# A change to a kernel

A Trainium2 kernel in Tile for eight cores. Each change is traced through the code before it is run; then its result is given, and at the end why.

## The inputs

From the reference program:

~~~python
kernel_name = 'mk_adaln_d1_jaxref_r4_600426'
_drawn_inputs = setup_float32
def setup_float32(seed: int=0):
    np.random.seed(seed)
    _w = jnp.asarray
    def _L0_attn_setup():
        import jax, jax.numpy as jnp
        import numpy as np
        D_MODEL = 256
        N_HEADS = 16
        D_HEAD = 64
        B, S = (8, 256)
        EPS = 1.1920929e-07
        key = jax.random.key(0)
        k1, k2, k3 = jax.random.split(key, 3)
        x = jax.random.normal(k1, (B, S, D_MODEL), dtype=jnp.float32)
        W_qkv = jax.random.normal(k2, (3 * N_HEADS * D_HEAD, D_MODEL), dtype=jnp.float32) * 0.02
        b_qkv = jnp.zeros((3 * N_HEADS * D_HEAD,), dtype=jnp.float32)
        W_o = jax.random.normal(k3, (D_MODEL, N_HEADS * D_HEAD), dtype=jnp.float32) * 0.02
        b_o = jnp.zeros((D_MODEL,), dtype=jnp.float32)
        return {'x': x, 'W_qkv': W_qkv, 'b_qkv': b_qkv, 'W_o': W_o, 'b_o': b_o}
    _L0_attn_in = _L0_attn_setup()
    def _L0_ffn_setup():
        import jax, jax.numpy as jnp
        import numpy as np
        B, S, D, H, E = (8, 512, 256, 1024, 16)
        key = jax.random.key(0)
        ks = jax.random.split(key, 4)
        sd = 1.0 / np.sqrt(D).astype(np.float32)
        sh = 1.0 / np.sqrt(H).astype(np.float32)
        return {'x': jax.random.normal(ks[0], (B, S, D), jnp.float32), 'Wg': jax.random.normal(ks[1], (D, E), jnp.float32) * sd, 'bg': jnp.zeros((E,), jnp.float32), 'W1': jax.random.normal(ks[2], (E, D, H), jnp.float32) * sd, 'b1': jnp.zeros((E, H), jnp.float32), 'W2': jax.random.normal(ks[3], (E, H, D), jnp.float32) * sh, 'b2': jnp.zeros((E, D), jnp.float32)}
    _L0_ffn_in = _L0_ffn_setup()
    _L0_c = _w((lambda *s: np.random.randn(*s).astype(np.float32) * 0.05)(4, 256))
    _L0_wmod = _w((lambda *s: np.random.randn(*s).astype(np.float32) * 0.05)(256, 6 * 256) * 256 ** (-0.5))
    _d = {'L0_attn_x': _L0_attn_in['x'], 'L0_attn_W_qkv': _L0_attn_in['W_qkv'], 'L0_attn_b_qkv': _L0_attn_in['b_qkv'], 'L0_attn_W_o': _L0_attn_in['W_o'], 'L0_attn_b_o': _L0_attn_in['b_o'], 'L0_ffn_Wg': _L0_ffn_in['Wg'], 'L0_ffn_bg': _L0_ffn_in['bg'], 'L0_ffn_W1': _L0_ffn_in['W1'], 'L0_ffn_b1': _L0_ffn_in['b1'], 'L0_ffn_W2': _L0_ffn_in['W2'], 'L0_ffn_b2': _L0_ffn_in['b2'], 'L0_c': _L0_c, 'L0_wmod': _L0_wmod}
    _x0 = _d['L0_attn_x']
    _d['L0_attn_x'] = jax.random.normal(jax.random.fold_in(jax.random.key(0), 1), (4, 1024, 256), dtype=_x0.dtype)
    del _x0
    return _d
def setup_float32(seed=0):
    import zlib
    import numpy as np
    out = dict(_drawn_inputs(seed))
    spreads = {'L0_attn_b_qkv': (0.0, 0.333),
     'L0_attn_b_o': (0.0, 0.296),
     'L0_ffn_bg': (0.0, 0.501),
     'L0_ffn_b1': (0.0, 0.8),
     'L0_ffn_b2': (0.0, 0.8)}
    factors = {'L0_attn_W_qkv': 4.907}
    for name, (base, spread) in spreads.items():
        noise = np.random.default_rng([zlib.crc32(name.encode()), seed]).standard_normal(out[name].shape)
        drawn = base * np.exp(spread * noise) if base else spread * noise
        out[name] = jnp.asarray(drawn.astype(out[name].dtype))
    for name, factor in factors.items():
        out[name] = (out[name] * factor).astype(out[name].dtype)
    return out
def setup_inputs():
    return {k: jnp.asarray(v).astype(jnp.bfloat16) for k, v in setup_float32(0).items()}
~~~

## The kernel

This version passes the check below.

~~~python
from contextlib import ExitStack
import ml_dtypes
import numpy as np
import concourse.bass as bass
from concourse import mybir
BF = mybir.dt.bfloat16
F32 = mybir.dt.float32
I32 = mybir.dt.int32
ALU = mybir.AluOpType
ACTF = mybir.ActivationFunctionType
AX = mybir.AxisListType
GROUPS = [list(range(8))]
BIG = -1.0e30
def input_shard_spec():
    all8 = ("core_a", "core_b", "hbm")
    return {
        "L0_attn_x": (("core_a", "core_b"), None, None),
        "L0_attn_W_qkv": ("hbm", None),
        "L0_attn_b_qkv": ("hbm",),
        "L0_ffn_W1": (all8, None, None),
        "L0_ffn_b1": (all8, None),
        "L0_ffn_W2": (all8, None, None),
        "L0_ffn_b2": (all8, None),
    }
def const_bf16():
    c = np.zeros((128, 1024), np.float32)
    k = np.arange(128)
    c[:, 0:128] = np.eye(128)
    for p in range(128):
        for half in range(2):
            r = half * 64 + (p % 64)
            c[p, 128 + half * 128 : 256 + half * 128] = k > r
            c[p, 384 + half * 128 + r] = BIG
    c[:, 640:768] = 1.0
    c[:, 768:896] = k[:, None] < k[None, :]
    c[:, 896:1024] = k[None, :]
    return c.astype(ml_dtypes.bfloat16)
CF_ID, CF_RE, CF_E, CF_R32, CF_R64, CF_BASE, CF_S, CF_R512, CF_N = 0, 128, 144, 208, 272, 336, 400, 402, 914
def const_f32():
    c = np.zeros((128, CF_N), np.float32)
    c[:, CF_ID : CF_ID + 128] = np.eye(128)
    c[:, CF_RE : CF_RE + 16] = 16 - np.arange(16)
    c[:, CF_E : CF_E + 64] = np.tile(np.arange(16) * 256.0, 4)
    c[:, CF_R32 : CF_R32 + 64] = np.tile(np.arange(32) != 0, 2)
    c[:, CF_R64 : CF_R64 + 64] = np.tile(np.arange(16) != 0, 4)
    tt = np.arange(32)
    c[:, CF_BASE : CF_BASE + 64] = np.tile(((tt % 8) * 4 + tt // 8) * 128.0, 2)
    p = np.arange(128)
    c[:, CF_S] = p
    c[:, CF_S + 1] = p + 128
    c[:, CF_R512 : CF_R512 + 512] = np.tile(np.arange(32) != 0, 16)
    return c
def kernel(tc, ins, outs):
    with ExitStack() as st:
        build(tc, ins, outs, st)
def build(tc, ins, outs, st):
    nc = tc.nc
    V, A, P, G, S = nc.vector, nc.scalar, nc.tensor, nc.gpsimd, nc.sync
    out = outs[0]
    x, Wqkv, bqkv = ins["L0_attn_x"], ins["L0_attn_W_qkv"], ins["L0_attn_b_qkv"]
    Wo, bo = ins["L0_attn_W_o"], ins["L0_attn_b_o"]
    Wg, bg = ins["L0_ffn_Wg"], ins["L0_ffn_bg"]
    W1, b1, W2, b2 = ins["L0_ffn_W1"], ins["L0_ffn_b1"], ins["L0_ffn_W2"], ins["L0_ffn_b2"]
    cin, wmod = ins["L0_c"], ins["L0_wmod"]
    cb_d = nc.inline_tensor(const_bf16())
    cf_d = nc.inline_tensor(const_f32())
    cst = st.enter_context(tc.sbuf_pool(name="cst", bufs=1))
    wk = st.enter_context(tc.sbuf_pool(name="wk", bufs=3))
    pep = st.enter_context(tc.sbuf_pool(name="pep", bufs=10))
    ps = st.enter_context(tc.psum_pool(name="ps", bufs=3))
    pz = st.enter_context(tc.psum_pool(name="pz", bufs=2))
    slots = {
        "hT": "s1", "zall": "s1", "x_sb": "s2", "x1": "s2", "y": "s3", "y2": "s3", "sq": "s4", "xg": "s4",
        "rr": "s5", "sbr": "s5", "h2f": "s5", "wm": "s6", "yT": "s6", "wq": "s7", "woT": "s7", "wT": "s8",
        "cal": "s8", "wo": "s9", "tf": "s9", "qT0": "q0", "qT1": "q1", "qT2": "q2", "qT3": "q3", "kT0": "k0",
        "kT1": "k1", "kT2": "k2", "kT3": "k3", "h2": "q0", "hs": "q1", "hg": "q2", "hgT": "q3", "ysb": "k0",
        "yg": "k1", "fo": "k2", "ct": "k3", "vv": "vv", "h1": "vv", "zT0": "z0", "pin": "z0",
    }
    def T(shape, dt, name):
        return cst.tile(shape, dt, name=name, tag=slots.get(name, name))
    def PS(shape, dt, name):
        return ps.tile(shape, dt, name=name, tag="s")
    def PZ(shape, dt, name):
        return pz.tile(shape, dt, name=name, tag="z")
    c_sb = T([4, 256], BF, "c_sb")
    A.dma_start(out=c_sb[:], in_=cin[:, :])
    x_sb = T([128, 8, 256], BF, "x_sb")
    xv = x[0].rearrange("(t p) d -> p t d", p=128)
    for q in range(4):
        S.dma_start(out=x_sb[:, 2 * q : 2 * q + 2], in_=xv[:, 2 * q : 2 * q + 2])
    cb = T([128, 1024], BF, "cb")
    A.dma_start(out=cb[:], in_=cb_d[:, :])
    wm = T([128, 2, 1536], BF, "wm")
    wmv = wmod[:, :].rearrange("(k p) n -> p k n", p=128)
    A.dma_start(out=wm[:, :, 0:512], in_=wmv[:, :, 0:512])
    wq = T([128, 3, 4, 256], BF, "wq")
    wqv = Wqkv[:, :].rearrange("(b p j) d -> j p b d", p=128, j=3)
    for j in range(3):
        S.dma_start(out=wq[:, j], in_=wqv[j])
    brow = T([1, 1536], BF, "brow")
    A.dma_start(out=brow[:], in_=bqkv[:].unsqueeze(0))
    cf = T([128, CF_N], F32, "cf")
    S.dma_start(out=cf[:], in_=cf_d[:, :])
    S.dma_start(out=wm[:, :, 512:1536], in_=wmv[:, :, 512:1536])
    wo = T([128, 2, 1024], BF, "wo")
    S.dma_start(out=wo[:], in_=Wo[:, :].rearrange("(k p) f -> p k f", p=128))
    wgb = T([128, 2, 16], BF, "wgb")
    S.dma_start(out=wgb[:], in_=Wg[:, :].rearrange("(k p) e -> p k e", p=128))
    bgb = T([128, 16], BF, "bgb")
    S.dma_start(out=bgb[:], in_=bg[:].unsqueeze(0).to_broadcast([128, 16]))
    bob = T([128, 256], BF, "bob")
    S.dma_start(out=bob[:], in_=bo[:].unsqueeze(0).to_broadcast([128, 256]))
    b1r = T([16, 128], BF, "b1r")
    S.dma_start(out=b1r[:], in_=b1[:, :].rearrange("e (m p) -> (e m) p", p=128))
    b2b = T([128, 2, 256], BF, "b2b")
    S.dma_start(out=b2b[:], in_=b2[:, :].unsqueeze(0).to_broadcast([128, 2, 256]))
    w1 = T([128, 2, 2, 1024], BF, "w1")
    w2 = T([128, 2, 8, 256], BF, "w2")
    for e in range(2):
        S.dma_start(out=w1[:, e], in_=W1[e].rearrange("(k p) h -> p k h", p=128))
        S.dma_start(out=w2[:, e], in_=W2[e].rearrange("(m p) d -> p m d", p=128))
    idb = cb[:, 0:128]
    mskA = cb[:, 128:384].rearrange("p (h k) -> p h k", h=2)
    mskB = cb[:, 384:640].rearrange("p (h k) -> p h k", h=2)
    oneb, trib, iorow = cb[:, 640:768], cb[:, 768:896], cb[:, 896:1024]
    idf = cf[:, CF_ID : CF_ID + 128]
    eps5 = T([128, 2], F32, "eps5")
    V.memset(eps5[:, 0:1], 1e-5)
    V.memset(eps5[:, 1:2], 1.1920929e-07)
    A.preload_act_table_set("natural_log_exp_and_others")
    pidv = V.partition_id()
    pc = PZ([128, 2, 4], BF, "pc")
    for k in range(2):
        P.transpose(pc[:, k], c_sb[:, k * 128 : k * 128 + 128], idb[0:4, 0:4])
    sg = T([128, 3, 8], F32, "sg")
    pcv = pc[:].rearrange("p k b -> p (k b)")
    A.activation(out=sg[:, 0], in_=pcv, func=ACTF.Exp, scale=-1.0)
    V.tensor_scalar_add(out=sg[:, 0], in0=sg[:, 0], scalar1=1.0)
    V.reciprocal(out=sg[:, 1], in_=sg[:, 0])
    V.tensor_mul(out=sg[:, 2], in0=sg[:, 1], in1=pcv)
    sT = T([128, 3, 2, 4], BF, "sT")
    sTv = sT[:].rearrange("p s k b -> p s (k b)")
    V.tensor_copy(out=sTv[:, 0], in_=sg[:, 2])
    V.tensor_sub(out=sg[:, 0], in0=sg[:, 2], in1=sTv[:, 0])
    V.tensor_copy(out=sTv[:, 1], in_=sg[:, 0])
    V.tensor_sub(out=sg[:, 1], in0=sg[:, 0], in1=sTv[:, 1])
    V.tensor_copy(out=sTv[:, 2], in_=sg[:, 1])
    modT = T([128, 12, 4], F32, "modT")
    def mod_part(c0, c1):
        pm = PZ([128, 8, 12], F32, "pm")
        for c in range(c0, c1):
            for k in range(2):
                P.matmul(
                    pm[:, c - c0], lhsT=wm[:, k, c * 128 : c * 128 + 128], rhs=sT[:, :, k],
                    start=(k == 0), stop=(k == 1),
                )
        V.tensor_reduce(
            out=modT[:, c0:c1], in_=pm[:, 0 : c1 - c0].rearrange("p c (s b) -> p c b s", s=3), axis=AX.X, op=ALU.add
        )
    mod_part(0, 4)
    mo = T([128, 4], F32, "mo")
    V.tensor_copy(out=mo[:].unsqueeze(2), in_=modT[:, 0:4, bass.ds(pidv // 2, 1)])
    V.tensor_scalar_add(out=mo[:, 2:4], in0=mo[:, 2:4], scalar1=1.0)
    bs = T([128, 8, 6], F32, "bs")
    mv = T([128, 8, 2], F32, "mv")
    rs = T([128, 8], F32, "rs")
    y = T([128, 8, 256], BF, "y")
    hT = T([128, 2, 1024], F32, "hT")
    sq = T([128, 2, 1024], BF, "sq")
    hn = T([128, 2, 1024], BF, "hn")
    rr = T([128, 1024], F32, "rr")
    for hf in range(2):
        t0 = hf * 4
        for t in range(t0, t0 + 4):
            V.bn_stats(out=bs[:, t], in_=x_sb[:, t])
            V.bn_aggr(out=mv[:, t], in_=bs[:, t])
        A.activation(out=rs[:, t0 : t0 + 4], in_=mv[:, t0 : t0 + 4, 1], func=ACTF.Ln, bias=eps5[:, 0:1])
        A.activation(out=rs[:, t0 : t0 + 4], in_=rs[:, t0 : t0 + 4], func=ACTF.Exp, scale=-0.5)
        for t in range(t0, t0 + 4):
            V.tensor_scalar(
                out=y[:, t], in0=x_sb[:, t], scalar1=mv[:, t, 0:1], scalar2=rs[:, t : t + 1],
                op0=ALU.subtract, op1=ALU.mult,
            )
        cs = slice(hf * 512, hf * 512 + 512)
        py = PS([128, 2, 4, 128], BF, "py")
        for k in range(2):
            for t in range(4):
                P.transpose(py[:, k, t], y[:, t0 + t, k * 128 : k * 128 + 128], idb)
        for k in range(2):
            src = py[:, k].rearrange("p t q -> p (t q)")
            if k == 0:
                V.tensor_scalar(
                    out=hT[:, k, cs], in0=src, scalar1=mo[:, 2 + k : 3 + k], scalar2=mo[:, k : k + 1],
                    op0=ALU.mult, op1=ALU.add,
                )
                A.activation(out=sq[:, k, cs], in_=hT[:, k, cs], func=ACTF.Square)
            else:
                A.activation(
                    out=hT[:, k, cs], in_=src, func=ACTF.Identity, scale=mo[:, 2 + k : 3 + k], bias=mo[:, k : k + 1]
                )
                G.tensor_mul(out=sq[:, k, cs], in0=hT[:, k, cs], in1=hT[:, k, cs])
        pr = PZ([128, 512], F32, "pr")
        for k in range(2):
            P.matmul(pr[:], lhsT=oneb, rhs=sq[:, k, cs], start=(k == 0), stop=(k == 1))
        A.activation(out=rr[:, cs], in_=pr[:], func=ACTF.Ln, scale=1.0 / 256, bias=eps5[:, 1:2])
        A.activation(out=rr[:, cs], in_=rr[:, cs], func=ACTF.Exp, scale=-0.5)
        for k in range(2):
            eng = V if k == 0 else G
            eng.tensor_mul(out=hn[:, k, cs], in0=hT[:, k, cs], in1=rr[:, cs])
    wT = T([128, 3, 2, 512], BF, "wT")
    def w_transpose(j):
        pw = PS([128, 2, 512], BF, "pw")
        for k in range(2):
            for b in range(4):
                P.transpose(pw[:, k, b * 128 : b * 128 + 128], wq[:, j, b, k * 128 : k * 128 + 128], idb)
        A.copy(out=wT[:, j], in_=pw[:])
    for j in range(3):
        w_transpose(j)
    pb = PS([128, 520], F32, "pb")
    bv3 = brow[:].rearrange("o (f j) -> o j f", j=3)
    P.matmul(pb[:, 0:512], lhsT=oneb[0:1, :], rhs=bv3[:, 2], start=True, stop=True)
    for j in range(2):
        for b in range(4):
            P.matmul(
                pb[:, 512 + j * 4 + b : 513 + j * 4 + b], lhsT=bv3[:, j, b * 128 : b * 128 + 128],
                rhs=oneb[0:1, 0:1], start=True, stop=True,
            )
    bvb = T([128, 520], F32, "bvb")
    V.tensor_copy(out=bvb[:], in_=pb[:])
    qT = [T([128, 1024], BF, f"qT{p}") for p in range(4)]
    kT = [T([128, 1024], BF, f"kT{p}") for p in range(4)]
    vv = T([128, 8, 512], BF, "vv")
    def proj_qk(p, j, h):
        dst = (qT, kT)[j][p]
        pq = PZ([128, 512], F32, "pq")
        for k in range(2):
            P.matmul(
                pq[:], lhsT=wT[:, j, k, p * 128 : p * 128 + 128], rhs=hn[:, k, h * 512 : h * 512 + 512],
                start=(k == 0), stop=(k == 1),
            )
        bcol = bvb[:, 512 + j * 4 + p : 513 + j * 4 + p]
        if j == 0:
            A.activation(out=dst[:, h * 512 : h * 512 + 512], in_=pq[:], func=ACTF.Identity, bias=bcol)
        else:
            V.tensor_scalar_add(out=dst[:, h * 512 : h * 512 + 512], in0=pq[:], scalar1=bcol)
    def proj_v(t):
        pv = PZ([128, 512], F32, "pv")
        for k in range(2):
            P.matmul(
                pv[:], lhsT=hn[:, k, t * 128 : t * 128 + 128], rhs=wT[:, 2, k], start=(k == 0), stop=(k == 1),
            )
        V.tensor_tensor(out=vv[:, t], in0=pv[:], in1=bvb[:, 0:512], op=ALU.add)
    zT = [T([128, 1024], BF, f"zT{p}") for p in range(4)]
    zall = T([128, 4, 8, 128], BF, "zall")
    def exchange(dst, src, pattern, kind="rearrange"):
        with tc.collective(replica_groups=GROUPS, shared_outs=[dst], sems=1) as cc:
            inc = cc.remote_dma_broadcast_einops(dst, src, remote_sem=cc.sems[0], **{kind: pattern})
            cc.wait_inc(cc.sems[0], inc, acquire=[dst])
    xo8 = T([128, 8, 256], BF, "xo8")
    exchange(xo8[:], x_sb[:], "R p S f -> S p R f")
    class Pair:
        def __init__(self, p):
            self.p = p
            self.sm = wk.tile([128, 8, 2], F32, name="sm")
            self.rc = wk.tile([128, 8, 2], F32, name="rc")
            self.vs = wk.tile([128, 8, 2, 64], BF, name="vs")
            self.pes = []
        def scores(self, i):
            p = self.p
            N = 1024 - 128 * i
            nm = wk.tile([128, 2], F32, name="nm")
            pe = pep.tile([128, 2, 1024], BF, name="pe", tag="pe")
            self.pes.append(pe)
            if i < 4:
                ap = [PS([128, 1024], F32, "st")[:, 0:N] for _ in range(2)]
            else:
                s2 = PS([128, 2, 512], F32, "st2")
                ap = [s2[:, h, 0:N] for h in range(2)]
            ks = slice(i * 128, i * 128 + 128)
            for m in range(2):
                for h in range(2):
                    hs = slice(h * 64, h * 64 + 64)
                    P.matmul(
                        ap[h][:, m * 64 : m * 64 + 64], lhsT=mskA[hs, m], rhs=mskB[hs, m, m * 64 : m * 64 + 64],
                        start=(m == 0), stop=False, skip_group_check=True,
                    )
            for c0 in range(0, N, 512):
                c1 = min(N, c0 + 512)
                for h in range(2):
                    hs = slice(h * 64, h * 64 + 64)
                    P.matmul(
                        ap[h][:, c0:c1], lhsT=kT[p][hs, ks], rhs=qT[p][hs, i * 128 + c0 : i * 128 + c1],
                        start=(c0 > 0), stop=True, skip_group_check=True,
                    )
            if i < 4:
                for h in range(2):
                    V.tensor_reduce(out=nm[:, h : h + 1], in_=ap[h], axis=AX.X, op=ALU.max, negate=True)
            else:
                V.tensor_reduce(out=nm[:], in_=s2[:, :, 0:N], axis=AX.X, op=ALU.max, negate=True)
            for h in range(2):
                A.activation(
                    out=pe[:, h, 0:N], in_=ap[h], func=ACTF.Exp, bias=nm[:, h : h + 1],
                    accum_out=self.sm[:, i, h : h + 1],
                )
        def scale_v(self, i0, i1):
            n, p = i1 - i0, self.p
            V.reciprocal(out=self.rc[:, i0:i1], in_=self.sm[:, i0:i1])
            G.tensor_mul(
                out=self.vs[:, i0:i1],
                in0=vv[:, i0:i1, p * 128 : p * 128 + 128].rearrange("p i (h d) -> p i h d", h=2),
                in1=self.rc[:, i0:i1].unsqueeze(3).to_broadcast([128, n, 2, 64]),
            )
        def pv(self, half, i0, i1):
            q0 = half * 512
            last = 3 if half == 0 else 7
            if i0 == 0:
                self.zp = PZ([128, 512], F32, "zp")
            for i in range(i0, i1):
                a = max(q0, i * 128)
                for h in range(2):
                    P.matmul(
                        self.zp[h * 64 : h * 64 + 64, a - q0 : 512], lhsT=self.vs[:, i, h],
                        rhs=self.pes[i][:, h, a - i * 128 : q0 + 512 - i * 128],
                        start=(i == 0), stop=(i == last), skip_group_check=True,
                    )
            if i1 == last + 1:
                V.tensor_copy(out=zT[self.p][:, q0 : q0 + 512], in_=self.zp[:])
        def send(self):
            p = self.p
            exchange(zall[:, p], zT[p][:].rearrange("p (s q) -> p s q", s=8), "R p S q -> S p R q")
    prev = None
    def attn(p):
        nonlocal prev
        c = Pair(p)
        c.scores(0)
        if prev is not None:
            prev.pv(1, 4, 8)
            prev.send()
        c.scores(1)
        if p == 0:
            for t in range(4):
                proj_v(t)
        if p < 3:
            for j in range(2):
                c.scores(2 + j)
                for h in range(2):
                    proj_qk(p + 1, j, h)
        else:
            c.scores(2)
            c.scores(3)
        c.scale_v(0, 4)
        c.scores(4)
        c.pv(0, 0, 4)
        c.scores(5)
        if p == 0:
            for t in range(4, 8):
                proj_v(t)
        c.scores(6)
        c.pv(1, 0, 4)
        c.scores(7)
        c.scale_v(4, 8)
        prev = c
    for j in range(2):
        for h in range(2):
            proj_qk(0, j, h)
    attn(0)
    mod_part(4, 12)
    mr = T([128, 4, 4, 2], F32, "mr")
    mt = T([128, 3, 8], F32, "mt")
    mch = lambda v: modT[:, 2 * v : 2 * v + 2, :].rearrange("p k b -> p b k")
    for slot, vsrc in ((0, 2), (3, 5)):
        m3 = mt[:].rearrange("p s (b k) -> p s b k", k=2)
        V.tensor_scalar(out=m3[:, 0], in0=mch(vsrc), scalar1=0.0, scalar2=None, op0=ALU.is_ge)
        V.tensor_scalar_max(out=m3[:, 1], in0=mch(vsrc), scalar1=0.25)
        V.tensor_scalar_min(out=m3[:, 2], in0=mch(vsrc), scalar1=-0.25)
        V.tensor_sub(out=m3[:, 1], in0=m3[:, 1], in1=m3[:, 2])
        V.tensor_mul(out=m3[:, 1], in0=m3[:, 1], in1=m3[:, 0])
        V.tensor_add(out=mr[:, slot], in0=m3[:, 1], in1=m3[:, 2])
    V.tensor_scalar_add(out=mr[:, 1], in0=mch(4), scalar1=1.0)
    V.tensor_copy(out=mr[:, 2], in_=mch(3))
    pmr = PZ([32, 128], F32, "pmr")
    P.transpose(pmr[:], mr[:].rearrange("p v b k -> p (v b k)"), idf)
    mrow = T([32, 128], F32, "mrow")
    V.tensor_copy(out=mrow[:], in_=pmr[:])
    mod_d = nc.dram_tensor("mod_d", [32, 128], F32)
    S.dma_start(out=mod_d[:, :], in_=mrow[:])
    bc = T([128, 4, 4, 256], F32, "bc")
    S.dma_start(
        out=bc[:].rearrange("p v b d -> p (v b d)"),
        in_=mod_d[:, :].rearrange("a b -> (a b)").unsqueeze(0).to_broadcast([128, 4096]),
    )
    wgf = T([128, 2, 16], F32, "wgf")
    V.tensor_copy(out=wgf[:], in_=wgb[:])
    wgm = T([128, 4, 2, 16], F32, "wgm")
    sbr = T([128, 4, 2, 128], F32, "sbr")
    G.tensor_copy(out=sbr[:], in_=mr[:, 2].unsqueeze(3).to_broadcast([128, 4, 2, 128]))
    pcs = PZ([128, 4, 16], F32, "pcs")
    for b in range(4):
        for k in range(2):
            V.tensor_scalar_mul(out=wgm[:, b, k], in0=wgf[:, k], scalar1=mr[:, 1, b, k : k + 1])
            P.matmul(pcs[:, b], lhsT=sbr[:, b, k], rhs=wgf[:, k], start=(k == 0), stop=(k == 1))
    lc = T([128, 4, 16], F32, "lc")
    V.tensor_add(out=lc[:], in0=pcs[:], in1=bgb[:].unsqueeze(1).to_broadcast([128, 4, 16]))
    woT = T([128, 8, 256], BF, "woT")
    for g in range(2):
        pw = PS([128, 4, 256], BF, "pwo")
        for c in range(4):
            for k in range(2):
                P.transpose(
                    pw[:, c, k * 128 : k * 128 + 128], wo[:, k, (g * 4 + c) * 128 : (g * 4 + c) * 128 + 128], idb
                )
        A.copy(out=woT[:, g * 4 : g * 4 + 4], in_=pw[:])
    pb1 = PZ([128, 16], BF, "pb1")
    P.transpose(pb1[:], b1r[:], idb[0:16, 0:16])
    b1T = T([128, 2, 8], F32, "b1T")
    V.tensor_copy(out=b1T[:], in_=pb1[:].rearrange("p (e m) -> p e m", e=2))
    xg = T([128, 4, 256], F32, "xg")
    G.tensor_mul(out=xg[:], in0=bc[:, 0], in1=bob[:].unsqueeze(1).to_broadcast([128, 4, 256]))
    G.tensor_add(out=xg[:], in0=xg[:], in1=xo8[:].rearrange("p (b h) f -> p b h f", h=2)[:, :, 0])
    for p in range(1, 4):
        attn(p)
    prev.pv(1, 4, 8)
    prev.send()
    pp = [PS([128, 2, 512], F32, f"pp{g}") for g in range(2)]
    for p in range(4):
        for b in range(4):
            for hh in range(2):
                P.matmul(
                    pp[b // 2][:, b % 2, 0:256], lhsT=zall[:, p, 2 * b + hh], rhs=woT[:, hh * 4 + p],
                    start=(p == 0 and hh == 0), stop=(p == 3 and hh == 1),
                )
    x1 = T([128, 4, 256], F32, "x1")
    y2 = T([128, 4, 256], F32, "y2")
    h2f = T([128, 4, 256], F32, "h2f")
    h2 = T([128, 4, 256], BF, "h2")
    bs2 = T([128, 4, 6], F32, "bs2")
    mv2 = T([128, 4, 2], F32, "mv2")
    rs2 = T([128, 4], F32, "rs2")
    yT = T([128, 4, 2, 128], F32, "yT")
    plg = PZ([128, 4, 16], F32, "plg")
    for b in range(4):
        V.tensor_mul(out=x1[:, b], in0=pp[b // 2][:, b % 2, 0:256], in1=bc[:, 0, b])
        V.tensor_add(out=x1[:, b], in0=x1[:, b], in1=xg[:, b])
        V.bn_stats(out=bs2[:, b], in_=x1[:, b])
        V.bn_aggr(out=mv2[:, b], in_=bs2[:, b])
        A.activation(out=rs2[:, b : b + 1], in_=mv2[:, b, 1:2], func=ACTF.Ln, bias=eps5[:, 0:1])
        A.activation(out=rs2[:, b : b + 1], in_=rs2[:, b : b + 1], func=ACTF.Exp, scale=-0.5)
        V.tensor_scalar(
            out=y2[:, b], in0=x1[:, b], scalar1=mv2[:, b, 0:1], scalar2=rs2[:, b : b + 1],
            op0=ALU.subtract, op1=ALU.mult,
        )
        pyt = PZ([128, 2, 128], F32, "pyt")
        for k in range(2):
            P.transpose(pyt[:, k], y2[:, b, k * 128 : k * 128 + 128], idf)
        A.copy(out=yT[:, b], in_=pyt[:])
        for k in range(2):
            P.matmul(plg[:, b], lhsT=yT[:, b, k], rhs=wgm[:, b, k], start=(k == 0), stop=(k == 1))
        G.tensor_mul(out=h2f[:, b], in0=y2[:, b], in1=bc[:, 1, b])
        G.tensor_add(out=h2[:, b], in0=h2f[:, b], in1=bc[:, 2, b])
    bc16 = lambda ap: ap.unsqueeze(2).to_broadcast([128, 4, 16])
    lg = T([128, 4, 16], F32, "lg")
    mx = T([128, 4], F32, "mx")
    k1 = T([128, 4, 16], F32, "k1")
    km = T([128, 4], F32, "km")
    oh = T([128, 4, 16], BF, "oh")
    V.tensor_add(out=lg[:], in0=plg[:], in1=lc[:])
    V.tensor_reduce(out=mx[:], in_=lg[:], axis=AX.X, op=ALU.max)
    V.tensor_tensor(out=k1[:], in0=lg[:], in1=bc16(mx[:]), op=ALU.is_equal)
    V.tensor_mul(out=k1[:], in0=k1[:], in1=cf[:, CF_RE : CF_RE + 16].unsqueeze(1).to_broadcast([128, 4, 16]))
    V.tensor_reduce(out=km[:], in_=k1[:], axis=AX.X, op=ALU.max)
    V.tensor_tensor(out=oh[:], in0=k1[:], in1=bc16(km[:]), op=ALU.is_equal)
    prk = PZ([128, 2, 64], F32, "prk")
    ohv = oh[:].rearrange("p b e -> p (b e)")
    P.matmul(prk[:, 0], lhsT=oneb, rhs=ohv, start=True, stop=True)
    P.matmul(prk[:, 1], lhsT=trib, rhs=ohv, start=True, stop=True)
    co = T([128, 2, 64], F32, "co")
    rk = T([128, 64], F32, "rk")
    V.tensor_copy(out=co[:, 0], in_=prk[:, 0])
    V.tensor_tensor_scan(
        out=co[:, 1], data0=cf[:, CF_R64 : CF_R64 + 64], data1=co[:, 0], initial=0.0, op0=ALU.mult, op1=ALU.add
    )
    V.tensor_sub(out=co[:, 1], in0=co[:, 1], in1=co[:, 0])
    cal = T([128, 8, 128], F32, "cal")
    exchange(cal[:], co[:].rearrange("p a f -> p (a f)"), "R p f -> S p R f", "repeat")
    V.tensor_add(out=rk[:], in0=prk[:, 1], in1=co[:, 1])
    V.tensor_mul(out=k1[:], in0=rk[:].rearrange("p (b e) -> p b e", b=4), in1=oh[:])
    lp = T([128, 4], F32, "lp")
    V.tensor_reduce(out=lp[:], in_=k1[:], axis=AX.X, op=ALU.add)
    perm = T([128, 4, 128], BF, "perm")
    hs = T([128, 4, 256], BF, "hs")
    pso = [PS([128, 2, 512], F32, f"pso{g}") for g in range(2)]
    for b in range(4):
        V.tensor_scalar(out=perm[:, b], in0=iorow, scalar1=lp[:, b : b + 1], scalar2=None, op0=ALU.is_equal)
        P.matmul(pso[b // 2][:, b % 2, 0:256], lhsT=perm[:, b], rhs=h2[:, b], start=True, stop=True)
        if b % 2 == 0:
            A.copy(out=hs[:, b], in_=pso[b // 2][:, b % 2, 0:256])
        else:
            V.tensor_copy(out=hs[:, b], in_=pso[b // 2][:, b % 2, 0:256])
    htab = nc.dram_tensor("htab", [4096, 256], BF)
    exchange(htab[:, :].rearrange("(r b p) f -> r b p f", r=8, b=4), hs[:], "R p b f -> S R b p f", "repeat")
    ex = T([128, 4, 16], F32, "ex")
    gate = T([128, 4], F32, "gate")
    V.tensor_sub(out=lg[:], in0=lg[:], in1=bc16(mx[:]))
    A.activation(out=ex[:], in_=lg[:], func=ACTF.Exp)
    V.tensor_reduce(out=gate[:], in_=ex[:], axis=AX.X, op=ALU.add)
    V.reciprocal(out=gate[:], in_=gate[:])
    calv = cal[:].rearrange("p r (a b e) -> p a e b r", a=2, b=4)
    c2 = T([128, 2, 2, 4, 8], F32, "c2")
    for a in range(2):
        V.tensor_copy(out=c2[:, a], in_=calv[:, a, bass.ds(pidv * 2, 2)])
    c2f = c2[:].rearrange("p a e b r -> p a (e b r)")
    p0 = T([128, 64], F32, "p0")
    dd = T([128, 64], F32, "dd")
    dl = T([128, 2, 32], F32, "dl")
    V.tensor_tensor_scan(
        out=p0[:], data0=cf[:, CF_R32 : CF_R32 + 64], data1=c2f[:, 0], initial=0.0, op0=ALU.mult, op1=ALU.add
    )
    V.tensor_sub(out=p0[:], in0=p0[:], in1=c2f[:, 0])
    V.tensor_sub(out=dd[:], in0=c2f[:, 1], in1=p0[:])
    V.tensor_add(out=dd[:], in0=dd[:], in1=cf[:, CF_BASE : CF_BASE + 64])
    ddv = dd[:].rearrange("p (e t) -> p e t", e=2)
    V.tensor_copy(out=dl[:, :, 0:1], in_=ddv[:, :, 0:1])
    V.tensor_sub(out=dl[:, :, 1:32], in0=ddv[:, :, 1:32], in1=ddv[:, :, 0:31])
    cmp = T([128, 2, 2, 32], F32, "cmp")
    b4 = [128, 2, 2, 32]
    sid = cf[:, CF_S : CF_S + 2]
    for e in range(2):
        V.tensor_tensor(
            out=cmp[:, e], in0=p0[:].rearrange("p (e t) -> p e t", e=2)[:, e].unsqueeze(1).to_broadcast([128, 2, 32]),
            in1=sid.unsqueeze(2).to_broadcast([128, 2, 32]), op=ALU.is_le,
        )
        V.tensor_mul(out=cmp[:, e], in0=cmp[:, e], in1=dl[:, e].unsqueeze(1).to_broadcast([128, 2, 32]))
    ix = T([128, 2, 2], F32, "ix")
    V.tensor_reduce(out=ix[:], in_=cmp[:], axis=AX.X, op=ALU.add)
    V.tensor_add(out=ix[:], in0=ix[:], in1=sid.unsqueeze(1).to_broadcast([128, 2, 2]))
    ixi = T([128, 4], I32, "ixi")
    V.tensor_scalar(
        out=ixi[:], in0=ix[:].rearrange("p e s -> p (e s)"), scalar1=0.0, scalar2=4095.0, op0=ALU.max, op1=ALU.min
    )
    hg = T([128, 4, 256], BF, "hg")
    for j in range(4):
        G.indirect_dma_start(
            out=hg[:, j], out_offset=None, in_=htab[:, :],
            in_offset=bass.IndirectOffsetOnAxis(ap=ixi[:, j : j + 1], axis=0),
        )
    hgT = T([128, 2, 512], BF, "hgT")
    h1 = T([128, 2, 8, 256], BF, "h1")
    ysb = T([128, 2, 2, 256], BF, "ysb")
    for e in range(2):
        pg = PS([128, 2, 256], BF, "pg")
        for sb in range(2):
            for k in range(2):
                P.transpose(pg[:, k, sb * 128 : sb * 128 + 128], hg[:, e * 2 + sb, k * 128 : k * 128 + 128], idb)
        V.tensor_copy(out=hgT[:, :, e * 256 : e * 256 + 256], in_=pg[:])
        for m4 in range(2):
            ph = PS([128, 4, 256], F32, "ph")
            for mi in range(4):
                m = m4 * 4 + mi
                for k in range(2):
                    P.matmul(
                        ph[:, mi], lhsT=w1[:, e, k, m * 128 : m * 128 + 128], rhs=hgT[:, k, e * 256 : e * 256 + 256],
                        start=(k == 0), stop=(k == 1),
                    )
                if m % 2 == 0:
                    A.activation(out=h1[:, e, m], in_=ph[:, mi], func=ACTF.Relu, bias=b1T[:, e, m : m + 1])
                else:
                    V.tensor_scalar(
                        out=h1[:, e, m], in0=ph[:, mi], scalar1=b1T[:, e, m : m + 1], scalar2=0.0,
                        op0=ALU.add, op1=ALU.max,
                    )
        py_ = PS([128, 2, 512], F32, "py_")
        for sb in range(2):
            for m in range(8):
                P.matmul(
                    py_[:, sb, 0:256], lhsT=h1[:, e, m, sb * 128 : sb * 128 + 128], rhs=w2[:, e, m],
                    start=(m == 0), stop=(m == 7),
                )
            V.tensor_add(out=ysb[:, e, sb], in0=py_[:, sb, 0:256], in1=b2b[:, e])
    ytab = nc.dram_tensor("ytab", [4096, 256], BF)
    exchange(
        ytab[:, :].rearrange("(r b p) f -> r b p f", r=8, b=4), ysb[:].rearrange("p e s f -> p (e s) f"),
        "R p b f -> S R b p f", "repeat",
    )
    ct = T([128, 16, 4, 8], F32, "ct")
    V.tensor_copy(out=ct[:], in_=calv[:, 0])
    pin = T([128, 16, 4, 8], F32, "pin")
    f3 = lambda t: t[:].rearrange("p e b r -> p (e b r)")
    V.tensor_tensor_scan(
        out=f3(pin), data0=cf[:, CF_R512 : CF_R512 + 512], data1=f3(ct), initial=0.0, op0=ALU.mult, op1=ALU.add
    )
    V.tensor_sub(out=f3(pin), in0=f3(pin), in1=f3(ct))
    ps4 = T([128, 4, 16], F32, "ps4")
    V.tensor_sub(out=rk[:], in0=rk[:], in1=co[:, 1])
    V.tensor_add(
        out=ps4[:].unsqueeze(3), in0=pin[:].rearrange("p e b r -> p b e r")[:, :, :, bass.ds(pidv, 1)],
        in1=rk[:].rearrange("p (b e) -> p b e", b=4).unsqueeze(3),
    )
    V.tensor_mul(out=ps4[:], in0=ps4[:], in1=oh[:])
    pos = T([128, 4], F32, "pos")
    eb = T([128, 4], F32, "eb")
    V.tensor_reduce(out=pos[:], in_=ps4[:], axis=AX.X, op=ALU.add)
    V.tensor_mul(out=k1[:], in0=cf[:, CF_E : CF_E + 64].rearrange("p (b e) -> p b e", b=4), in1=oh[:])
    V.tensor_reduce(out=eb[:], in_=k1[:], axis=AX.X, op=ALU.add)
    keep = T([128, 4], F32, "keep")
    V.tensor_scalar(out=keep[:], in0=pos[:], scalar1=256.0, scalar2=None, op0=ALU.is_lt)
    V.tensor_mul(out=gate[:], in0=gate[:], in1=keep[:])
    V.tensor_scalar_min(out=pos[:], in0=pos[:], scalar1=255.0)
    sli = T([128, 4], I32, "sli")
    V.tensor_add(out=sli[:], in0=pos[:], in1=eb[:])
    yg = T([128, 4, 256], BF, "yg")
    fo = T([128, 4, 256], BF, "fo")
    fin = [pep.tile([128, 8, 256], BF, name="fin", tag="pe") for b in range(4)]
    tf = T([128, 4, 256], F32, "tf")
    for b in range(4):
        G.indirect_dma_start(
            out=yg[:, b], out_offset=None, in_=ytab[:, :],
            in_offset=bass.IndirectOffsetOnAxis(ap=sli[:, b : b + 1], axis=0),
        )
    for b in range(4):
        V.scalar_tensor_tensor(
            out=tf[:, b], in0=yg[:, b], scalar=gate[:, b : b + 1], in1=bc[:, 3, b], op0=ALU.mult, op1=ALU.mult
        )
        V.tensor_add(out=fo[:, b], in0=tf[:, b], in1=x1[:, b])
    for b in range(4):
        exchange(fin[b][:], fo[:, b], "R p f -> S p R f", "repeat")
        S.dma_start(out=out[b].rearrange("(r p) d -> p r d", p=128), in_=fin[b][:])
~~~

## The check

Each version is built for the chip and then run in the instruction-level simulator with its race detector on. The run must end, and the outputs must be finite and agree with the reference within bounds. A version can fail by a data race, a semaphore race, a deadlock, NaN or inf, wrong values, a read of memory that it has not written, or a refusal by the build. The simulator fills memory that was never written with NaN and refuses most reads of bytes that still belong to an earlier tile. Tile gives a tile its slot at its first write; tiles of one tag take their slots in the order in which the code first writes them, while other ready work may be reordered; a deadlock over slots is found when the kernel is built.

## Change 1, to the kernel above

~~~diff
--- before.py
+++ after.py
@@ -265,41 +265,36 @@
             self.rc = wk.tile([128, 8, 2], F32, name="rc")
             self.vs = wk.tile([128, 8, 2, 64], BF, name="vs")
             self.pes = []
-        def scores(self, i):
+        def scores(self, i, h0=0):
             p = self.p
             N = 1024 - 128 * i
+            nh = 1 if i < 4 else 2
             nm = wk.tile([128, 2], F32, name="nm")
-            pe = pep.tile([128, 2, 1024], BF, name="pe", tag="pe")
-            self.pes.append(pe)
-            if i < 4:
-                ap = [PS([128, 1024], F32, "st")[:, 0:N] for _ in range(2)]
-            else:
-                s2 = PS([128, 2, 512], F32, "st2")
-                ap = [s2[:, h, 0:N] for h in range(2)]
+            if h0 == 0:
+                self.pes.append(pep.tile([128, 2, 1024], BF, name="pe", tag="pe"))
+            pe = self.pes[i]
+            heads = range(h0, h0 + nh)
+            st = PS([128, nh, 1024 // nh], F32, "st")
             ks = slice(i * 128, i * 128 + 128)
             for m in range(2):
-                for h in range(2):
+                for h in heads:
                     hs = slice(h * 64, h * 64 + 64)
                     P.matmul(
-                        ap[h][:, m * 64 : m * 64 + 64], lhsT=mskA[hs, m], rhs=mskB[hs, m, m * 64 : m * 64 + 64],
+                        st[:, h - h0, m * 64 : m * 64 + 64], lhsT=mskA[hs, m], rhs=mskB[hs, m, m * 64 : m * 64 + 64],
                         start=(m == 0), stop=False, skip_group_check=True,
                     )
             for c0 in range(0, N, 512):
                 c1 = min(N, c0 + 512)
-                for h in range(2):
+                for h in heads:
                     hs = slice(h * 64, h * 64 + 64)
                     P.matmul(
-                        ap[h][:, c0:c1], lhsT=kT[p][hs, ks], rhs=qT[p][hs, i * 128 + c0 : i * 128 + c1],
+                        st[:, h - h0, c0:c1], lhsT=kT[p][hs, ks], rhs=qT[p][hs, i * 128 + c0 : i * 128 + c1],
                         start=(c0 > 0), stop=True, skip_group_check=True,
                     )
-            if i < 4:
-                for h in range(2):
-                    V.tensor_reduce(out=nm[:, h : h + 1], in_=ap[h], axis=AX.X, op=ALU.max, negate=True)
-            else:
-                V.tensor_reduce(out=nm[:], in_=s2[:, :, 0:N], axis=AX.X, op=ALU.max, negate=True)
-            for h in range(2):
+            V.tensor_reduce(out=nm[:, 0:nh], in_=st[:, :, 0:N], axis=AX.X, op=ALU.max, negate=True)
+            for h in heads:
                 A.activation(
-                    out=pe[:, h, 0:N], in_=ap[h], func=ACTF.Exp, bias=nm[:, h : h + 1],
+                    out=pe[:, h, 0:N], in_=st[:, h - h0, 0:N], func=ACTF.Exp, bias=nm[:, h - h0 : h - h0 + 1],
                     accum_out=self.sm[:, i, h : h + 1],
                 )
         def scale_v(self, i0, i1):
@@ -324,7 +319,10 @@
                         start=(i == 0), stop=(i == last), skip_group_check=True,
                     )
             if i1 == last + 1:
-                V.tensor_copy(out=zT[self.p][:, q0 : q0 + 512], in_=self.zp[:])
+                if half == 0:
+                    V.tensor_copy(out=zT[self.p][:, q0 : q0 + 512], in_=self.zp[:])
+                else:
+                    A.copy(out=zT[self.p][:, q0 : q0 + 512], in_=self.zp[:])
         def send(self):
             p = self.p
             exchange(zall[:, p], zT[p][:].rearrange("p (s q) -> p s q", s=8), "R p S q -> S p R q")
@@ -332,33 +330,35 @@
     def attn(p):
         nonlocal prev
         c = Pair(p)
-        c.scores(0)
+        c.scores(0, 0)
+        c.scores(0, 1)
         if prev is not None:
             prev.pv(1, 4, 8)
             prev.send()
-        c.scores(1)
+        c.scores(1, 0)
+        c.scores(1, 1)
+        c.scale_v(0, 2)
         if p == 0:
             for t in range(4):
                 proj_v(t)
-        if p < 3:
-            for j in range(2):
-                c.scores(2 + j)
-                for h in range(2):
-                    proj_qk(p + 1, j, h)
-        else:
-            c.scores(2)
-            c.scores(3)
-        c.scale_v(0, 4)
+        for i in range(2, 4):
+            for h in range(2):
+                if p < 3:
+                    proj_qk(p + 1, i - 2, h)
+                c.scores(i, h)
+        c.scale_v(2, 4)
         c.scores(4)
-        c.pv(0, 0, 4)
+        c.pv(0, 0, 2)
         c.scores(5)
+        c.scale_v(4, 6)
+        c.pv(0, 2, 4)
         if p == 0:
             for t in range(4, 8):
                 proj_v(t)
         c.scores(6)
         c.pv(1, 0, 4)
         c.scores(7)
-        c.scale_v(4, 8)
+        c.scale_v(6, 8)
         prev = c
     for j in range(2):
         for h in range(2):
~~~

### Trace

1. The hunks, in the diff's order.
   - `scores(self, i, h0=0)` handles one head per call for i < 4 and both heads for i ≥ 4. It allocates one `st` of shape [128, nh, 1024 // nh] from the PSUM tag "s" (3 slots). `pe` is allocated only when `h0 == 0`. `nm` (tag "nm", 3 slots) is now one tile per call.
   - The mask matmuls, score matmuls and exponentials index `st[:, h - h0, ...]`, and the exponentials' bias `nm[:, h - h0 ...]`; the maximum takes `st[:, :, 0:N]` into `nm[:, 0:nh]`.
   - `pv` evacuates `zp` on `A.copy` for the second half.
   - `attn` reorders: two calls each for i = 0..3; `scale_v` in four parts (0,2), (2,4), (4,6), (6,8); `pv(0, 0, 4)` split into (0,2) and (2,4); each `proj_qk` precedes its `scores(i, h)`. The tiles concerned include `vs`, `vv`, `rc`, `sm`, `zp`, `qT`, `kT`.

2. PSUM size. For i < 4, `st` is [128, 1, 1024] F32, which is 4096 bytes or two 2 KiB banks. For i ≥ 4 it is [128, 2, 512], again two banks, one per head. Three "s" slots take 6 banks and two "z" slots take 2, so 8 in all. The footprint is unchanged.

3. Do the accumulation flags survive?
   - i = 0, h0 = 1: heads is range(1, 2), so the index is 0. m = 0 writes columns 0:64 with `start=True`; m = 1 writes 64:128 with start False onto clear bits and overwrites. The scores chunk 0:512 has `start=(c0 > 0)` False: it adds over 0:128 and overwrites 128:512. Chunk 512:1024 starts its own bank.
   - i = 3: N = 640, with chunks 0:512 and 512:640. i = 7: N = 128, one chunk per head in separate banks.
   
   The Trainium skill's PSUM page states that `first_mm` clears only the bank holding the output, so neither head clears the other's bits.

4. Maximum and exponential. For nh = 1 the reduce takes [128, 1, N] into `nm[:, 0:1]`, and the bias is `nm[:, 0:1]`. For nh = 2, h0 = 0, it takes [128, 2, N] into `nm[:, 0:2]`, and the biases are columns 0 and 1. The call with h0 = 1 reads column 0 of its own fresh `nm`. Every bias column has a writer. `accum_out=self.sm[:, i, h : h + 1]` keeps the absolute head, so `sm[:, i]` is full only after both calls.

5. Is `pe` right on the second call? `self.pes[i]` exists because h0 = 0 ran before it for each i, and for i ≥ 4 the default h0 = 0 appends. The order of first writes is still 0..7. "pe" has 10 slots: a pair holds 8, and the next pair's i = 0 and 1 take the other two. i = 2 comes after `prev.pv(1, 4, 8)`, the last reader of the earlier pair. No slot cycle appears here.

6. "z" slots. `pv(0, 0, 2)` takes a `zp` and holds it across `scores(5)`, which uses only "s", until `pv(0, 2, 4)` copies it out. `pv(1, 0, 4)` holds one through `scores(7)` and the next pair's i = 0. After attn(0), `mod_part(4, 12)` and its successors rotate through the other slot. At `pv(0, 2, 4)`, i1 = 4 = last + 1, so the copy is issued; `i0 == 0` holds only at the first part, so `zp` is not replaced. The new `A.copy` reads PSUM and writes SBUF, which ScalarE may do.

7. `scale_v` reads three things: `sm[:, i0:i1]`, `rc[:, i0:i1]` just written, and
   `in0=vv[:, i0:i1, p * 128 : p * 128 + 128]`. `sm[:, 0:2]` is written by the four calls before `scale_v(0, 2)`, and `sm[:, 4:6]` by `scores(4)` and `scores(5)`. That input is sound. Who writes `vv` before the first `scale_v`?

8. The only writer of `vv` is `proj_v(t)`: `V.tensor_tensor(out=vv[:, t], in0=pv[:], ...)`. It is called only inside `attn` under `if p == 0`. In program order, attn(0) now runs:
   - `scores(0, 0)`, `scores(0, 1)`; prev is None.
   - `scores(1, 0)`, `scores(1, 1)`.
   - `c.scale_v(0, 2)`, reading `vv[:, 0:2, 0:128]`.
   - then `for t in range(4): proj_v(t)`, writing `vv[:, 0]` to `vv[:, 3]`.
   
   The read of `vv[:, 0:2]` therefore comes before its first write in the traced program. Before the change, `scale_v(0, 4)` stood after this loop.

9. Could scheduling move the writes ahead? Tile's dependencies are tracked from access history in traced order, so the later `proj_v` write is a write after a read and must follow the multiply. The reordering freedom is confined to ready work without such a dependency, so the intended data cannot reach this multiply.

10. Could older bytes make the read harmless? `vv` has tag "vv", shared only with `h1`, whose first write is in the expert phase. Nothing filled that slot earlier, and at this read `vv` has had no first write at all, so it has not received its slot. Those bytes are unwritten; if the read ran, `vs[:, 0:2]` would become NaN and flow through `pv(0, 0, 2)` into `zT0`.

11. The same question for the other parts at p = 0. `scale_v(2, 4)` follows `proj_v(0..3)`, so it is covered. `c.scale_v(4, 6)` stands after `scores(5)` and before `for t in range(4, 8): proj_v(t)`, so `vv[:, 4:6]` is read unwritten too: a second instance, this time with the tile already placed. `scale_v(6, 8)` follows both loops and is sound. For p = 1..3 all of `vv` is filled.

12. Remaining place: `proj_qk(p + 1, i - 2, h)` writes `qT[p+1]` for i = 2 and `kT[p+1]` for i = 3, both halves, the same four calls as before. They are complete before the next pair's scores.

13. Weighing. The score split, the banks, the flags, the pools and the ScalarE copy all hold together. The certain fault is in attn(0): `scale_v(0, 2)` takes V rows that `proj_v` has not yet produced, and `scale_v(4, 6)` repeats it. It does not depend on the schedule. NaN would be its downstream effect, while the read of unwritten memory comes first. How the builder words a read of a tile without a slot is not in the printed lines; the nature of the fault is an unwritten read. The forecast is a failure by reading never-written `vv`.

Verdict before the run: it reads memory that it has not written, or goes out of bounds (chance of passing: 2 in 100).

### Result

The version read memory that it had not written, or went out of bounds.

~~~text
concourse.bass_interp.WorkerFailure: Worker process crashed during simulation: 6 (exit code 1), 7 (exit code 1), 8 (exit code 1)
Worker 6 raised RuntimeError: Attempt to read data for sbuf tensor vv_310 (id: 44) accessed memory that's uninitialized
(The other workers' errors are in this exception's `raised`, and on stderr.)
~~~

## Trying a fix

Steps 8 and 11 of the trace found this fault. The tensor `vv_310` in worker 6's message is likely `vv`, which in `attn(0)` both `c.scale_v(0, 2)` and `c.scale_v(4, 6)` read before the `proj_v` loops write those rows. Each call belongs after its loop.

~~~diff
--- before.py
+++ after.py
@@ -338,8 +338,8 @@
         c.scores(1, 0)
         c.scores(1, 1)
-        c.scale_v(0, 2)
         if p == 0:
             for t in range(4):
                 proj_v(t)
+        c.scale_v(0, 2)
         for i in range(2, 4):
             for h in range(2):
@@ -351,9 +351,9 @@
         c.pv(0, 0, 2)
         c.scores(5)
-        c.scale_v(4, 6)
         c.pv(0, 2, 4)
         if p == 0:
             for t in range(4, 8):
                 proj_v(t)
+        c.scale_v(4, 6)
         c.scores(6)
         c.pv(1, 0, 4)
~~~

Every row of `vv` is now written before a `scale_v` reads it. `vs[:, 0:2]` is still ready before `pv(0, 0, 2)`, and `vs[:, 4:6]` before the next pair's `pv(1, 4, 8)`. Tile sizes and the order of PSUM tiles stay as in the failing version: six banks of tag "s", two of "z". A second fault could hide in the split scores or the held `zp`, but steps 3 to 6 found both sound. Chance of passing: 92 in 100.

The patched version passed the check.

The run confirms the fault and the patch, though the patched version was not run on a chip. The patch cures it: both reads now follow their writers, and all four parts of `scale_v` remain. It gives up issuing two parts ahead of `proj_v`; in every pair the reciprocal of `c.scale_v(4, 6)` now also follows the `zT` copy of the first half. Moving each `proj_v` loop up before its `scale_v` would also put the writes first. Neither hunk was tested alone.

## Why change 1 failed

The rule that decides the case comes from the traced order: Tile takes dependencies from accesses as the code issues them, so a `proj_v` that stands later is a write after the read and cannot supply it.

Before change 1, `c.scale_v(0, 4)` followed `proj_v` 0 to 3 and `c.scale_v(4, 8)` followed `proj_v` 4 to 7, which protected these reads.

On a chip. Nothing puts V into those bytes beforehand, so pair 0 would weight leftover contents into `zT0` for key blocks 0, 1, 4 and 5.

The trace in hindsight. The cause was reached. Step 8 decided it, by listing the order of calls in `attn(0)`; step 11 found the second instance, and the patched version has neither.

Step 10's "so it has not received its slot" rested on the slot rule, and step 13 left open how the builder would treat such a read. The first result settles that doubt: the program was built and ran, and the simulator refused the read, so the NaN of step 10 was not reached.

The first run stopped before any output was compared. The patched version keeps the footprint, the flags and the split use of `zp` from steps 2, 3 and 6, and its pass bears them out in the simulator. The message does not say which of the two reads was refused.

To carry over. When a change splits a step into parts and moves some of them earlier, list for each part the slice it reads and find the call that writes that slice. Do it on the first trip in particular, where a producer under `if p == 0` runs only once.
